# A change to a kernel

A Trainium2 kernel in raw Bass. Each change is traced through the code before it is run; then its result is given, and at the end why.

## The inputs

From the reference program:

~~~python
kernel_name = 'mk_vit_tower_cls_d4_tok_img768_r4_af86bf'
~~~

The reference program's inputs, by name, type and shape:

~~~text
x: float32 [64, 64, 64, 3]
cls_tok: float32 [1, 1, 192]
L0_tok_W: float32 [768, 192]
L0_tok_b: float32 [192]
L0_tok_pos_emb: float32 [16, 192]
L0_attn_qkv_w: float32 [576, 192]
L0_attn_qkv_b: float32 [576]
L0_attn_proj_w: float32 [192, 192]
L0_attn_proj_b: float32 [192]
L0_attn_q_norm_w: float32 [16]
L0_attn_k_norm_w: float32 [16]
L0_ffn_norm1_w: float32 [192]
L0_ffn_w_qkv: float32 [192, 1152]
L0_ffn_w_out: float32 [768, 192]
L0_ffn_norm2_w: float32 [192]
L0_ffn_w_router: float32 [192, 16]
L0_ffn_w_gate_up: float32 [16, 192, 768]
L0_ffn_w_down: float32 [16, 384, 192]
L1_attn_A_real: float32 [192, 64]
L1_attn_A_imag: float32 [192, 64]
L1_attn_B_mat: float32 [192, 64]
L1_attn_C_mat: float32 [192, 64]
L1_attn_log_delta: float32 [192]
L1_ffn_w1: float32 [768, 192]
L1_ffn_b1: float32 [768]
L1_ffn_alpha_w1: float32 [768]
L1_ffn_alpha_a1: float32 [192]
L1_ffn_w2: float32 [192, 768]
L1_ffn_b2: float32 [192]
L1_ffn_alpha_w2: float32 [192]
L1_ffn_alpha_a2: float32 [768]
L2_attn_qkv_w: float32 [576, 192]
L2_attn_qkv_b: float32 [576]
L2_attn_qkv_B: float32 [576, 192]
L2_attn_proj_w: float32 [192, 192]
L2_attn_proj_b: float32 [192]
L2_attn_proj_B: float32 [192, 192]
L2_ffn_moe0_W1: float32 [192, 768]
L2_ffn_moe0_b1: float32 [768]
L2_ffn_moe0_W2: float32 [768, 192]
L2_ffn_moe0_b2: float32 [192]
L2_ffn_A1_W: float32 [5, 192, 768]
L2_ffn_A1_b: float32 [5, 768]
L2_ffn_A2_W: float32 [5, 768, 192]
L2_ffn_A2_b: float32 [5, 192]
L2_ffn_G_W: float32 [6, 192, 2]
L2_ffn_mids: int32 [64]
L3_attn_sp_w: float32 [16, 192]
L3_attn_sp_b: float32 [16]
L3_attn_in_w: float32 [576, 192]
L3_attn_in_b: float32 [576]
L3_attn_out_w: float32 [192, 192]
L3_attn_out_b: float32 [192]
L3_attn_qw: float32 []
L3_ffn_Wg: float32 [192, 4]
L3_ffn_bg: float32 [4]
L3_ffn_W1: float32 [4, 192, 768]
L3_ffn_b1: float32 [4, 768]
L3_ffn_W2: float32 [4, 768, 192]
L3_ffn_b2: float32 [4, 192]
~~~

## The kernel

This version passes the check below. Parts that the changes do not touch are left out, as marked.

~~~python
from contextlib import ExitStack
import numpy as np
import concourse.bass as bass
from concourse import mybir
from concourse.alu_op_type import AluOpType as ALU
F32 = mybir.dt.float32
BF16 = mybir.dt.bfloat16
I32 = mybir.dt.int32
U32 = mybir.dt.uint32
ACT = mybir.ActivationFunctionType
AX_X = mybir.AxisListType.X
B = 64
# ... lines 13 to 64 left out
        E = router.wr.shape[2]
# ... lines 66 to 140 left out
    def overlapped(self, first, second, engine, start, stop=NC, begun=False):
# ... lines 142 to 211 left out
        E = self.dram["wr"].shape[2]
# ... lines 213 to 226 left out
        self.E, rows = up.shape[0], up.shape[1]
# ... lines 228 to 1233 left out
def stage_wide_attention(env, name, weights, n1, before, router, ahead=()):
# ... lines 1235 to 1267 left out
        before.mean_bank = before.var_banks[L] = 1
# ... lines 1269 to 1597 left out
def stage_routed_ffn(env, name, router, experts, src, E, K, TL, norm_out, load_experts=False, out=None):
# ... lines 1599 to 1613 left out
    with ExitStack() as ctx:
# ... lines 1615 to 1620 left out
        lg, pr, t1, t2 = (sb(n, [RT, NR, E]) for n in ("lg", "pr", "t1", "t2"))
        picked, place = sb("picked", [RT, K, NR, E]), sb("place", [RT, K, NR, E])
        before = sb("before", [RT, NR + 1, E])
        r0, r2 = sb("r0", [RT, NR]), sb("r2", [RT, K, NR])
        cnt = sb("cnt", [RT, 4, E])
        tile_sum, tile_expert = sb("tile_sum", [1, 2 * TL]), sb("tile_expert", [1, 2 * TL], I32)
        WIDTH = D if top2 else 2 * D
        LISTS = 2 if top2 else 1
        xtok = sb("xtok", [RT, K, NR, WIDTH])
        xs = sb("xs", [RT, 2, WIDTH])
        back, taken = sb("back", [RT, TL], U32), sb("taken", [RT, TL], U32)
        number, in_tile, lane = (sb(n, [RT, K, NR]) for n in ("number", "in_tile", "lane"))
        xf = sb("xf", [KU[0], 2, 2, RT])
        hid = sb("hid", [RT, 2, FN])
        hidt = sb("hidt", [128, 2, NH, RT])
        ys = sb("ys", [RT, 2, D])
        yb = [xtok[:, k, :, 0:D] for k in range(K)]
        if top2:
            share = sb("share", [RT, 2, NR])
            top8, at8, at = sb("top8", [RT, NR, 8]), sb("at8", [RT, NR, 8], U32), sb("at", [RT, K, NR])
            gs = sb("gs", [RT, 2, BW])
            part, weight = sb("part", [RT, TL]), sb("weight", [RT, K, NR])
            second = sb("second", [RT, TL])
            spare = xtok[:, 1].rearrange("p t d -> p (t d)")
            listed = spare[:, 0:K * NR * LISTS * TL].rearrange("p (k t l i) -> p k t l i", k=K, t=NR, l=LISTS)
            here = spare[:, K * NR * LISTS * TL:K * NR * (LISTS + 1) * TL].rearrange("p (k t i) -> p k t i", k=K, t=NR)
            room = [w[:].rearrange("p a t -> p (a t)") for w in env.whole]
            UP = FN2 + BW
            up_copy = [r[:, 0:UP] for r in room]
            down_copy = [r[:, UP:UP + NH * D].rearrange("p (j d) -> p j d", d=D) for r in room]
            low_copy = [r[:, UP + NH * D:UP + NH * D + BW] for r in room]
            tile_cmp = spare[0:1, K * NR * LISTS * TL:K * NR * LISTS * TL + 2 * TL * E].rearrange("p (i e) -> p i e", e=E)
            at_lane = experts.wd[:, E - 4:E].rearrange("p e j d -> p (e j d)").rearrange("p (k t r) -> p k t r", k=K, t=NR)
        else:
            bg, b2 = router.bg, router.b2
            up_copies, down_copies = sb("up_copies", [KU[0], 2, 2, FN2]), sb("down_copies", [128, 2, NH, D])
            up_copy, down_copy = ([w[:, p] for p in range(2)] for w in (up_copies, down_copies))
            rest, tile_cmp = sb("rest", [RT, TL, D]), sb("tile_cmp", [1, 2 * TL, E])[:]
            listed, here, at_lane = sb("listed", [RT, K, NR, LISTS, TL]), sb("here", [RT, K, NR, TL]), sb("at_lane", [RT, K, NR, RT])
        x_rows, y_rows, AT = env.x_rows[name], env.y_rows if top2 else out, TL * RT
        small_in, w_in = router.small_in, experts.w_in
        routed, exp_in, exp_out, chain = (sem(n) for n in ("routed", "logits_shifted", "logits_exp", "router_steps"))
        zeroed, prefix_ready, rank_ready, lanes_ready, tiles_ready = (
            sem(n) for n in ("zeroed", "prefix_ready", "rank_ready", "lanes_ready", "tiles_ready"))
        xt_ready, xt_moved, rows_out = sem("xt_ready"), sem("xt_moved"), sem("rows_out")
        early_read = sem("early_read")
        lists_ready, taken_ready, listed_read = sem("lists_ready"), sem("taken_ready"), sem("listed_read")
        w_ready, up_copied, down_copied = sem("w_ready"), sem("up_copied"), sem("down_copied")
        x_in, y_out = [sem("x0_in"), sem("x1_in")], [sem("y0_out"), sem("y1_out")]
        x_turned, x_moved, up_ready, acted, hid_ready, h_turned, h_moved, down_ready, y_moved = (
            sem(n) for n in ("x_turned", "x_moved", "up_ready", "acted", "hid_ready", "hid_turned", "hid_moved", "down_ready", "y_moved"))
        y_back = [sem(f"y{b}_back") for b in range(-(-NR // 2))]
        numbered, row_taken = sem("numbered"), sem("row_taken")
        out_turned, added, ones_ready, summed = sem("out_turned"), sem("added"), sem("ones_ready"), sem("summed")
        ln = Norm(env, name + "_ln", env.x, added, [-(-(c + 1) * CW // RT) for c in range(NC)], var_banks=(1, 6, 7, 1), left=2 if norm_out else 0)
        assert ln.counts == [3, 5, 7, 9] and NR == 9
        block = ctx.enter_context(nc.Block())
        def rows(t):
            return LAST if t == NR - 1 else RT
        def wait(eng, s, value):
            if not isinstance(value, int) or value > 0:
                eng.wait_ge(s, value)
        def tiles_loop(eng, body):
            for i in range(2):
                body(i, i, 2)
            turns = (TL - 3) // 2
            with eng.Fori(1, turns) as it:
                for u in range(2):
                    body(it * 2 + u, u, 2)
            for i in range(2 * turns, TL):
                body(i, i % 2, min(2, TL - 1 - i))
        def i_half(i, p):
            return i // 2 if isinstance(i, int) else (i - p) // 2
        def read_back(eng, k):
            for b in range(-(-NR // 2)):
                t, n = 2 * b, min(2, NR - 2 * b)
                at = AT + k * T + t * RT
                if rows(t) == RT:
                    eng.dma_start(yb[k][:, t:t + n], y_rows[at:at + n * RT, :].rearrange("(t p) d -> p t d", p=RT)).then_inc(y_back[b], 16)
                else:
# ... lines 1701 to 1707 stand in the diff
                sp.wait_ge(w_in[e], experts.loaded)
                sp.sem_inc(w_ready, 1)
            if load_experts:
                for p in range(2):
                    sp.wait_ge(x_in[p], 16)
            for e in range(FIRST, E + 1):
                if e < E:
                    experts.load(sp, range(e, e + 1))
                if e > FIRST:
                    sp.wait_ge(w_in[e - 1], experts.loaded)
                    sp.sem_inc(w_ready, 1)
            for p in range(2):
                sp.wait_ge(y_out[p], 16 * ((TL + 1 - p) // 2))
            if norm_out:
                read_back(sp, 0)
        @block.tensor
        def _(pe):
            pe.wait_ge(small_in, 16 if top2 else 48)
            for t in range(EARLY, NR):
                for a in range(2):
                    last = nc.tensor.matmul(ps[7][0:rows(t), t * E:(t + 1) * E], src[:, a, t * RT:t * RT + rows(t)], wr[:, a], start=a == 0, stop=a == 1)
            last.then_inc(routed, 1)
            pe.wait_ge(early_read, 1)
            for t in range(NR):
                for a in range(2):
                    o = (t % 2) * D + a * HD
                    last = nc.tensor.transpose(ps[1 + t // 2][0:rows(t), o:o + HD], src[:, a, t * RT:t * RT + rows(t)], env.ident[0:HD, 0:HD])
                if t % 2 or t == NR - 1:
                    last.then_inc(xt_ready, 1)
            env.idle_products(5 if top2 else 2, 0)
            pe.wait_ge(prefix_ready, 1)
            nc.tensor.matmul(ps[6][:, 0:NR * E], env.earlier, chosen[:].rearrange("p t e -> p (t e)"), start=True, stop=False)
            nc.tensor.matmul(ps[6][:, 0:NR * E], env.ones, before[:, 0:NR].rearrange("p t e -> p (t e)"), start=False, stop=True)
            nc.tensor.matmul(ps[6][:, NR * E:(NR + 1) * E], env.ones, before[:, NR], start=True, stop=True).then_inc(rank_ready, 1)
            for t in range(0 if top2 else NR):
                if t % 2 == 0:
                    pe.wait_ge(xt_moved, t // 2 + 1)
                for a in range(2):
                    o = (t % 2) * D + a * HD
                    last = nc.tensor.transpose(ps[1 + t // 2][0:rows(t), o:o + HD], env.h[:, a, t * RT:t * RT + rows(t)], env.ident[0:HD, 0:HD])
                if t % 2 or t == NR - 1:
                    last.then_inc(xt_ready, 1)
            env.idle_products(7 if top2 else 2, 0)
            pe.wait_ge(xt_moved, (1 if top2 else 2) * -(-NR // 2))
            for k in range(K):
                for t in range(NR):
                    n = k * NR + t
                    if n % 3 == 0:
                        pe.wait_ge(lanes_ready, n // 3 + 1)
                    last = nc.tensor.matmul(ps[5][:, 0:LISTS * TL], at_lane[0:rows(t), k, t],
                                            listed[0:rows(t), k, t].rearrange("p l i -> p (l i)"), start=n == 0, stop=n == K * NR - 1)
            last.then_inc(lists_ready, 1)
            def turn_x(i, p):
                pe.wait_ge(x_in[p], i_half(i, p) * 16 + 16)
                wait(pe, x_moved, i)
                if top2:
                    nc.tensor.transpose(ps[0][:, 0:RT], xs[:, p, 0:128], env.ident)
                    nc.tensor.transpose(ps[0][0:REST, RT:2 * RT], xs[:, p, 128:D], env.ident)
                    last = nc.tensor.matmul(ps[0][REST:, RT:2 * RT], xs[:, p, 128:D], env.ident, start=True, stop=True)
                else:
                    for a in range(2):
                        last = nc.tensor.transpose(ps[0][0:HD, a * RT:(a + 1) * RT], xs[:, p, a * HD:(a + 1) * HD], env.ident)
                last.then_inc(x_turned, 1)
            def expert(i, loaded=False):
                e = pe.value_load(tile_expert[0:1, bass.ds(i * 2, 1)], min_val=0, max_val=E - 1)
                if loaded:
                    pe.wait_ge(w_ready, e + 1)
                return e
            def up(i, p, e):
                pe.wait_ge(x_moved, i + 1)
                pe.wait_ge(up_copied, i + 1)
                if top2:
                    wait(pe, hid_ready, i - 1)
                    for u in range(2):
                        to, cut = ps[2 + 2 * p + u], slice(u * BW, (u + 1) * BW)
                        nc.tensor.matmul(to[0:HT, 0:BW], xf[:, p, 0, 0:HT], wu[:, bass.ds(e, 1), cut].rearrange("p e f -> p (e f)"),
                                         start=True, stop=False)
                        nc.tensor.matmul(to[HT:RT, 0:BW], xf[:, p, 0, HT:RT], up_copy[p][:, cut], start=True, stop=False)
                    for u in range(2):
                        to, rest = ps[2 + 2 * p + u], slice(u * REST, (u + 1) * REST)
# ... lines 1788 to 2151 left out
def stage_convolution(env, name, quant, before, ahead=()):
# ... lines 2153 to 2484 left out
def stage_class_ffn(env, name, weights, before, ahead=()):
# ... lines 2486 to 2513 left out
        before.var_banks[L] = 1
# ... lines 2515 to 2718 left out
def build(nc, d, out, con_at, con_n):
    ctx = ExitStack()
    with ctx:
# ... lines 2722 to 2724 left out
        env.whole = [env.sb("x", [128, 2, T]), env.sb("x2", [128, 2, T])]
# ... lines 2726 to 2770 left out
        with ExitStack() as region:
            experts = ExpertWeights(env, region, "moe", of("moe"))
            last = stage_routed_ffn(env, "moe", moe_router, experts, env.x2, NE, 2, MOE_TILES, norm_out=True, load_experts=True)
# ... lines 2774 to 2865 left out
~~~

## The check

Each version is built for the chip and then run in the instruction-level simulator with its race detector on. The run must end, and the outputs must be finite and agree with the reference within bounds. A version can fail by a data race, a semaphore race, a deadlock, NaN or inf, wrong values, a read of memory that it has not written, or a refusal by the build. The simulator fills memory that was never written with NaN and refuses most reads of bytes that still belong to an earlier tile.

## Change 1, to the kernel above

~~~diff
--- before.py
+++ after.py
@@ -1701,7 +1701,7 @@
                     eng.dma_start(yb[k][0:LAST, t], y_rows[at:at + LAST, :]).then_inc(y_back[b], 16)
         @block.sync
         def _(sp):
-            FIRST = 7
+            FIRST = 3 if load_experts else E
             if load_experts:
                 experts.load(sp, range(FIRST))
             for e in range(min(E, FIRST)):
~~~

### Trace

1. The diff has one hunk with one line. In the SP program `FIRST = 7` becomes `FIRST = 3 if load_experts else E`. It alters the range of `experts.load(sp, range(FIRST))`, the trips of the `min(E, FIRST)` loop, and the start of `range(FIRST, E + 1)`. It touches `w_in[e]`, `w_ready`, the `x_in` waits, and the timing of the expert weight loads. No buffer, bank or shape changes.

2. Stage without loading (`load_experts=False`). Now FIRST = E. The first loop runs e = 0..E-1, each trip waiting `w_in[e]` and then incrementing `w_ready`: E increments. The `x_in` waits are skipped. The last loop is `range(E, E + 1)`, one trip: `e < E` is false and `e > FIRST` is false, so nothing is issued. For E up to 7 the old form also gave E increments and no load. For E above 7 the old form would itself have called `experts.load` for experts 7 and up. The printed call sites do not show this stage's E. `load_experts=False` together with `min(E, FIRST)` fits an E of at most 7, where the two forms are the same program.

3. Stage "moe" (`load_experts=True`, E = NE). First trips: experts 0, 1, 2 are loaded, then `w_in[0..2]` are waited for and `w_ready` reaches 3. Then SP waits for `x_in[0] >= 16` and `x_in[1] >= 16`. Last loop: e = 3 loads expert 3 and increments nothing, since `e > FIRST` is false. e = 4 loads expert 4, waits `w_in[3]`, and `w_ready` becomes 4. A middle trip e = 7 loads 7, waits `w_in[6]`, and `w_ready` becomes 7. The last trip e = E loads nothing, waits `w_in[E-1]`, and `w_ready` becomes E. Each expert is loaded once and counted once, in order, so `w_ready = e + 1` still means that experts 0..e have landed.

4. Does a reader take experts 3..6 before they land? The printed reader gate is `pe.wait_ge(w_ready, e + 1)` under `loaded`, with e taken from `tile_expert`. For e = 5 it waits for 6, which SP posts only after `w_in[5]` has its full count. The Trainium skill's DMA page says that only the full completion count means the data has landed, and the wait on `experts.loaded` is such a wait. The callers of `expert` are left out. The gate depends on e and not on FIRST, so the printed protocol holds at 3 as at 7.

5. Does a load overwrite storage still in use? `at_lane` lies in `experts.wd[:, E - 4:E]`, and PE reads it for the `lists_ready` products. Early loads now cover only experts 0..2, a subset of the old 0..6, so no new early write exists. Experts 3..6 move behind both `x_in` waits, the same point after which experts 7 and up were already loaded. Each expert has its own index in `wd`, so later loads do not recycle an earlier expert's bytes. This direction only reduces overlap with the scratch.

6. Can the `x_in` wait form a cycle, now that only three increments precede it? A cycle needs the gather of row tile 0 or 1 to wait for `w_ready` above 3. `xs` is `[RT, 2, WIDTH]`, so tiles 0 and 1 have separate slots and need no slot freed by a product. `turn_x` consumes `x_in` before `up`, and the weight wait sits on the consuming side. The instructions that issue the gathers are left out, so their exact place is not visible. Nothing printed makes a gather wait on weights. SP itself issues no gather in the printed program, so its waiting holds none back.

7. If a later tile needs expert 3 or more, PE stops at `w_ready >= 4` or higher. SP needs only the first 16 on each `x_in`, given by tiles 0 and 1, then loads on without asking PE for anything. So PE is released as each load completes. The final `y_out` waits come after all loads. This closes the loop question on the printed lines; the cost is only delay.

8. Semaphore values: `x_in[p] >= 16` is the same wait as before, merely reached sooner, and further increments keep it satisfied. `w_in[e]` is indexed per expert, so `w_in[3]` is not mixed with `w_in[4]` in flight. `w_ready` is incremented by SP alone in the printed lines.

9. Weighing: the counts telescope to E in both branches, and late experts are gated by value. The riskiest new access is the read of experts 3..6 whose loads now start after `x_in`; `pe.wait_ge(w_ready, e + 1)` closes it. What remains is an unseen gather that depends on weights, which would be a hang, or an unseen E in the other stage. The forecast is a pass with slightly later weight arrival.

Verdict before the run: it passes the check (chance of passing: 88 in 100).

### Result

The version passed the check. It also gave the right result on a Trainium2 chip.

## Why change 1 passed

A near version failed with a data race:

~~~text
RaceCondition: Single-core race (core 0)
WRITE(f3_wu) without proper synchronization with prior op WRITE(f3_wu) that updates f3_w3_in to 16, but this WRITE only waited on f3_w3_in >= 0 since its last clear or decrement (25 increments before that are not counted). Both are SDMA packets (numbered per (queue, engine) ring, over the whole run, in the order their producers registered them): prior is packets on HWDGE queue of SP (qSPDynamicHW) engines 0,1,2,3,4,5,6,7,8,9,10,11,12,13,14,15 (#238 on engine 0); current is packets on HWDGE queue of SP (qSPDynamicHW) engines 0,1,2,3,4,5,6,7,8,9,10,11,12,13,14,15 (#241 on engine 0): same ring (e [cut]
[cut]
~~~

From that version to this one:

~~~diff
--- before.py
+++ after.py
@@ -1702,5 +1702,5 @@
         @block.sync
         def _(sp):
-            FIRST = 3
+            FIRST = 3 if load_experts else E
             if load_experts:
                 experts.load(sp, range(FIRST))
~~~

The place that could most easily break is the stage built with `load_experts=False`, whose printed SP program does not call the opening `experts.load(sp, range(FIRST))`. The last loop, `for e in range(FIRST, E + 1)`, calls `experts.load` whenever `e < E`, without testing `load_experts`. With `FIRST = E` it makes one trip, e = E, which neither loads nor increments. The loop over `min(E, FIRST)` waits for all E loads and posts E increments of `w_ready`.

The near version had `FIRST = 3` in every stage. SP waited for `w_in[0]` to `w_in[2]`, then at e = 3 issued a load again. The message names two writes of `f3_wu`, the prior one updating `f3_w3_in` to 16, and a current one that had waited on it only for >= 0. The current write is likely expert 3's reload. The DMA skill page states that the same ring does not order two DMAs; the completion semaphore does. In the kernel before the change, 7 served as this bound as long as f3's E, not printed, is at most 7.

In "moe", experts 3 onward load after both `x_in` waits, once each. PE's `w_ready` wait of e + 1 matches SP's in-order increments.

The trace in hindsight. The forecast was right. Step 2 decided it: with FIRST = E the last loop is `range(E, E + 1)` and issues nothing, so the stage without loading never reloads. Step 9 nevertheless named the moe reads of experts 3..6 as the riskiest access, and the near version's message points to the f3 reload instead.

Recounted, `w_ready` is 3 after the first loop, 4 at e = 4, 7 at e = 7 and E at the end. Step 2's E of at most 7 was a guess; FIRST = E does not depend on it. Steps 4 and 6 rested on left-out callers of `expert` and the gathers; the pass settles the feared hang for this run in the simulator, and the chip gave the right result.

To carry over. When a loop's start bound also decides which loads are issued, run it for each flag setting: in the stage whose weights are already loaded, confirm that no trip reissues a load over a transfer whose completion semaphore was not waited for.
